# A change to a kernel

A Trainium2 kernel in Tile. Each change is traced through the code before it is run; then its result is given, and at the end why.

## The inputs

The reference program's inputs, by name, type and shape:

~~~text
x: float32 [16, 1024, 256]
adj: int32 [1024, 1024]
L0_gnn_mlp1_w: float32 [256, 512]
L0_gnn_mlp1_b: float32 [512]
L0_gnn_mlp2_w: float32 [512, 256]
L0_gnn_mlp2_b: float32 [256]
L0_gnn_W_fc: float32 [512, 512]
L0_gnn_a_fc: float32 [1024, 1]
L0_gnn_W_hand: float32 [256, 256]
L0_gnn_a_hand: float32 [512, 1]
L1_gnn_W: float32 [256, 256]
L1_gnn_a: float32 [512, 1]
~~~

## The kernel

This version passes the check below. Parts that the changes do not touch are left out, as marked.

~~~python
from contextlib import ExitStack
import concourse.bass as bass
import concourse.tile as tile
from concourse import mybir
from concourse._compat import with_exitstack
from concourse.masks import make_identity
F32 = mybir.dt.float32
BF16 = mybir.dt.bfloat16
I32 = mybir.dt.int32
U8 = mybir.dt.uint8
AF = mybir.ActivationFunctionType
OP = mybir.AluOpType
AX = mybir.AxisListType
PSUM = bass.MemoryType.PSUM
P = 128
HALF = 512
BIG = 1.0e30
EPS = 1e-5
SLOPE_A = 0.2
SLOPE_B = 0.01
from functools import partial
# ... lines 22 to 25 left out
def fast_path(ctx: ExitStack, tc: tile.TileContext, alarm, x, adj, w1, b1, w2, b2, w_fc, a_fc,
              w_hand, a_hand, w_l1, a_l1, out):
    nc = tc.nc
    NB, N, F = x.shape
    H = w1.shape[1]
    NT = N // P
    FC = F // P
    HC = H // P
    NH = N // HALF
    TH = HALF // P
    R = H + 2
    K = H + 1
    const = ctx.enter_context(tc.tile_pool(name="const", bufs=1))
    big = ctx.enter_context(tc.tile_pool(name="big", bufs=1))
    work = ctx.enter_context(tc.tile_pool(name="work", bufs=2))
    small = ctx.enter_context(tc.tile_pool(name="small", bufs=3))
# ... lines 42 to 47 left out
    def bc_psum(name):
        return psum.tile([P, NH * HALF], F32, tag="bc", name=name, bufs=1)
    def load_x(b, name):
        xt = big.tile([P, NT, F], F32, tag="x", name=f"{name}_{b}", bufs=3)
        nc.sync.dma_start(xt, x[b].rearrange("(t p) f -> p t f", p=P))
        return xt
    x_first = load_x(0, "xn")
    ident = const.tile([P, P], F32, name="ident")
    make_identity(nc, ident)
    ident16 = const.tile([P, P], BF16, name="ident16")
    nc.vector.tensor_copy(ident16, ident)
# ... lines 59 to 64 left out
    nc.gpsimd.affine_select(out=upto, in_=upto, pattern=[[1, P]], compare_op=OP.is_ge, fill=0.0,
                            base=0, channel_multiplier=-1)
    after = const.tile([P, P], F32, name="after")
    nc.vector.tensor_scalar(after, upto, -1.0, 1.0, op0=OP.mult, op1=OP.add)
    w1_sb = const.tile([P, FC, H], F32, name="w1_sb")
    nc.sync.dma_start(w1_sb, w1.rearrange("(c p) h -> p c h", p=P))
    b1_sb = const.tile([P, HC], F32, name="b1_sb")
    nc.sync.dma_start(b1_sb, b1.rearrange("(c p) -> p c", p=P))
    b2_sb = const.tile([P, FC], F32, name="b2_sb")
# ... lines 74 to 76 left out
    def attention_weight(src, vec, kc, fo, parts, name):
        per = fo // parts
        extra = 2 // parts
        lo = 0 if parts == 2 else extra
        t = const.tile([P, kc, parts, per + extra], F32, name=name)
        for g in range(parts):
            nc.sync.dma_start(
                t[:, :, g, lo:lo + per],
# ... lines 85 to 87 left out
        for s in range(2):
            col = t[:, :, s, per] if parts == 2 else t[:, :, 0, s]
            for c in range(kc):
                acc = small.tile([P, 2], F32, tag="wacc", name="wacc")
                for g in range(parts):
                    junk = work.tile([P, HALF], F32, tag="e1", name="wjunk")
                    nc.vector.scalar_tensor_tensor(
                        junk[:, :per], t[:, c, g, lo:lo + per], 1.0,
                        a_bc[:, s, g * per:(g + 1) * per], op0=OP.mult, op1=OP.mult,
# ... lines 97 to 102 left out
    wfc_sb = attention_weight(w_fc, a_fc, HC, H, 2, "wfc_sb")
    w2_sb = const.tile([P, HC, F], F32, name="w2_sb")
    nc.sync.dma_start(w2_sb, w2.rearrange("(c p) o -> p c o", p=P))
    wh_sb = attention_weight(w_hand, a_hand, FC, F, 1, "wh_sb")
    wl_sb = attention_weight(w_l1, a_l1, FC, F, 1, "wl_sb")
    ones = const.tile([P, 1], F32, name="ones")
    nc.vector.memset(ones, 1.0)
    b2_less = const.tile([P, FC], F32, name="b2_less")
    for c in range(FC):
        ps = tr_psum(f"b2_ps_{c}")
        for kc in range(HC):
            nc.tensor.matmul(ps[:, 0:1], lhsT=w2_sb[:, kc, c * P:(c + 1) * P], rhs=ones,
                             start=(kc == 0), stop=(kc == HC - 1))
        nc.vector.tensor_sub(b2_less[:, c:c + 1], b2_sb[:, c:c + 1], ps[:, 0:1])
    sorted_d = [nc.dram_tensor(f"sorted{k}", [N, R], F32, kind="Internal").ap() for k in range(2)]
    fine_d = [dram.tile([N + 1, 2 * K], F32, name=f"fine{k}") for k in range(2)]
    coarse_d = [dram.tile([P + 1, 2 * K], F32, name=f"coarse{k}") for k in range(2)]
    zero = work.tile([1, K], F32, tag="carry", name="zero", bufs=2)
    nc.vector.memset(zero, 0.0)
    for k in range(2):
        for s in range(2):
            nc.sync.dma_start(fine_d[k][N:N + 1, s * K:(s + 1) * K], zero)
            nc.sync.dma_start(coarse_d[k][s * P:s * P + 1, s * K:(s + 1) * K], zero)
# ... lines 126 to 128 left out
    def build_masks(t):
        a_t = work.tile([P, N], I32, tag="rows", name=f"adj_{t}")
        nc.sync.dma_start(a_t, adj[t * P:(t + 1) * P, :])
        valid = work.tile([P, N], BF16, tag="e1", name=f"valid_{t}")
# ... lines 133 to 136 left out
        nc.vector.tensor_scalar(low[:, 1:2], low[:, 1:2], 0.5, None, op0=OP.subtract)
# ... lines 138 to 149 left out
    NQ = N // PAIR
    ATT = 8
    def at(lo, hi, steps):
        for i, step in enumerate(steps):
            table.append((lo + (hi - lo) * i / len(steps), len(table), step))
    def wait_for(later, earlier, reason):
        tc.add_manual_dep(later.ins, earlier.ins.name,
                          mybir.DependencyInfo(mybir.DependencyClass.Sync,
                                               mybir.DependencyReason.DATA), reason=reason)
    def cols(t2d, first=0, n=None):
        n = t2d.shape[1] if n is None else n
        return [t2d[:, first + u:first + u + 1] for u in range(n)]
    def row_broadcast(dst, col):
        for u in range(len(col)):
            nc.tensor.transpose(dst[:, u * P:(u + 1) * P], col[u].to_broadcast([P, P]), ident)
    class Norm:
# ... lines 166 to 171 stand in the diff
                                     name=f"mv{self.name}")
                self.rstd = small.tile([P, NT], F32, tag="rstd", name=f"rstd{self.name}")
            st = small.tile([P, nc.vector.BN_STATS_DIM], F32, tag="stats", name="stats")
            nc.vector.bn_stats(st, self.get_x()[:, t, :])
            nc.vector.bn_aggr(self.mv[:, t, :], st)
        def root(self, h):
# ... lines 178 to 203 stand in the diff
        return range(h * TH, (h + 1) * TH)
    class Masked:
        def __init__(self, get_hT, w_sb, slope, b, which):
            self.get_hT, self.w_sb, self.slope, self.name = get_hT, w_sb, slope, f"{which}_{b}"
            self.hm = None
            self.att = {}
            self.out = {}
        def project(self, t):
            if self.hm is None:
                self.hm = big.tile([P, NT, 2 + F + 1], F32, tag="hm", name=f"hm{self.name}",
                                   bufs=2)
                nc.gpsimd.memset(self.hm[:, :, 2 + F:], 1.0)
            ps = mm_psum(f"p{self.name}_{t}")
            hT = self.get_hT()
            for c in range(FC):
                nc.tensor.matmul(ps[:, :2 + F], lhsT=hT[:, c, t * P:(t + 1) * P],
                                 rhs=self.w_sb[:, c, 0, :], start=(c == 0), stop=(c == FC - 1))
            nc.scalar.copy(self.hm[:, t, :2 + F], ps[:, :2 + F])
        def extremes(self):
# ... lines 223 to 226 left out
        def vectors(self):
# ... lines 228 to 236 left out
            nc.vector.tensor_scalar(top[:, 2:3], top[:, 0:1], slope - 1.0, None, op0=OP.mult)
            nc.vector.tensor_scalar(top[:, 3:4], top[:, 0:1], -slope, None, op0=OP.mult)
            nc.vector.scalar_tensor_tensor(trouble[:, 1:2], top[:, 0:1], top[:, 1:2],
                                           trouble[:, 1:2], op0=OP.subtract, op1=OP.max)
            self.qwd = qwd = small.tile([P, 3, NT], F32, tag="qwd", name=f"qwd{self.name}")
            nc.scalar.activation(qwd[:, 0, :], g, AF.Exp, scale=slope - 1.0)
            nc.scalar.activation(qwd[:, 1, :], f2, AF.Exp, bias=top[:, 2:3], scale=1.0 - slope)
            nc.scalar.activation(qwd[:, 2, :], f2, AF.Exp, bias=top[:, 3:4], scale=slope)
            nc.vector.tensor_scalar_max(qwd[:, 1, :], qwd[:, 1, :], W_MIN)
            nc.vector.tensor_scalar_max(qwd[:, 2, :], qwd[:, 2, :], D_MIN)
        def row(self):
            rows_ps = bc_psum(f"rowsps{self.name}")
            row_broadcast(rows_ps, cols(self.qwd[:, 0, :]))
            self.rows = work.tile([P, N], F32, tag="rows", name=f"rows{self.name}")
            nc.scalar.copy(self.rows, rows_ps)
        def scale(self, j):
            nc.scalar.activation(self.hm[:, j, 2:], self.hm[:, j, 2:], AF.Copy,
                                 scale=self.qwd[:, 2, j:j + 1])
        def weight(self, q, j):
            a_t = big.tile([P, PAIR], F32, tag="att", name=f"att{self.name}_{q}_{j}", bufs=ATT)
            nc.vector.scalar_tensor_tensor(a_t, self.rows[:, q * PAIR:(q + 1) * PAIR],
                                           self.qwd[:, 1, j:j + 1],
                                           edge[:, j, q * PAIR:(q + 1) * PAIR], op0=OP.max,
                                           op1=OP.mult)
# ... lines 261 to 268 left out
    class Gnn0(Masked):
        def finish(self, t, o_nat):
            ps, name = self.out[t], f"{self.name}_{t}"
            rec = small.tile([P, 1], F32, tag="rec1", name=f"rec{name}")
            nc.vector.reciprocal(rec, ps[:, F:F + 1])
            e = self.e = work.tile([P, F], F32, tag="e2", name=f"e{name}")
            nc.vector.tensor_scalar(e, ps[:, :F], rec, 0.0, op0=OP.mult, op1=OP.min)
            pos = work.tile([P, F], F32, tag="e1", name=f"pos{name}")
            nc.scalar.activation(pos, ps[:, :F], AF.Relu, scale=rec)
            nc.scalar.activation(e, e, AF.Exp)
            nc.scalar.activation(e, e, AF.Exp, bias=neg1)
            nc.gpsimd.tensor_add(pos, pos, o_nat[:, t, :])
            nc.gpsimd.tensor_add(e, e, pos)
            self.out[t] = e
        def update(self, t, xt):
# ... lines 284 to 296 stand in the diff
    class Dense:
        def __init__(self, b):
            self.b = b
            self.resT = self.h_nat = self.oT = self.o_nat = None
            self.hps = {}
            self.writers, self.readers = [], []
            self.parts = {}
            self.got = {}
        def mlp1(self, h, c, hT):
            if self.resT is None:
                self.resT = big.tile([P, HC, N], F32, tag="resT", name=f"resT_{self.b}", bufs=2)
            ps = mm_psum(f"m1_{self.b}_{h}_{c}")
            for kc in range(FC):
                nc.tensor.matmul(ps, lhsT=w1_sb[:, kc, c * P:(c + 1) * P],
                                 rhs=hT[:, kc, h * HALF:(h + 1) * HALF],
                                 start=(kc == 0), stop=(kc == FC - 1))
            nc.scalar.activation(self.resT[:, c, h * HALF:(h + 1) * HALF], ps, AF.Relu,
                                 bias=b1_sb[:, c:c + 1])
        def project(self, t, g):
# ... lines 316 to 320 left out
            for kc in range(HC):
                nc.tensor.matmul(ps[:, :F + 1], lhsT=self.resT[:, kc, t * P:(t + 1) * P],
                                 rhs=wfc_sb[:, kc, g, :], start=(kc == 0), stop=(kc == HC - 1))
# ... lines 324 to 327 left out
        def row(self):
# ... lines 329 to 334 left out
            self.r2 = work.tile([P, N], F32, tag="rows", name=f"r2_{b}")
# ... lines 336 to 340 left out
            nc.vector.tensor_scalar(self.top[:, 1:2], self.top[:, 0:1], -1.0, None, op0=OP.mult)
            nc.vector.tensor_scalar(self.top[:, 2:3], self.top[:, 0:1], -SLOPE_A, None,
                                    op0=OP.mult)
            self.ranks = small.tile([P, 3, NT], F32, tag="rank", name=f"rank_{b}")
            nc.gpsimd.memset(self.ranks[:, 0, :], 0.0)
            self.place = small.tile([P, NT], I32, tag="place", name=f"place_{b}")
        def rank(self, t):
            r2, rank = self.r2, self.ranks
            s = self.fs[:, 1, t:t + 1]
            junk = work.tile([P, N], U8, tag="junk", name=f"junk_{self.b}_{t}", bufs=1)
            if t:
                nc.vector.tensor_scalar(junk[:, :t * P], r2[:, :t * P], s, None, op0=OP.is_le,
                                        op1=OP.add, accum_out=rank[:, 0, t:t + 1])
            nc.vector.tensor_scalar(junk[:, t * P:], r2[:, t * P:], s, None, op0=OP.is_lt,
                                    op1=OP.add, accum_out=rank[:, 1, t:t + 1])
            nc.vector.scalar_tensor_tensor(junk[:, t * P:(t + 1) * P], r2[:, t * P:(t + 1) * P], s,
                                           after, op0=OP.is_equal, op1=OP.mult,
                                           accum_out=rank[:, 2, t:t + 1])
            nc.vector.scalar_tensor_tensor(self.place[:, t:t + 1], rank[:, 0, t:t + 1],
                                           rank[:, 1, t:t + 1], rank[:, 2, t:t + 1], op0=OP.add,
                                           op1=OP.add)
        def scatter(self, t):
# ... lines 363 to 366 left out
            if self.b >= 2:
                for reader in dense[self.b - 2].readers:
                    wait_for(made, reader, "the buffer is read")
            for other in self.writers:
                tc.declare_no_dep(made.ins, other.ins, query=mybir.DependencyQuery.ANY_SYNC,
                                  reason="distinct rows")
            self.writers.append(made)
        def query(self):
# ... lines 375 to 377 left out
            nc.scalar.activation(self.q, self.q, AF.Exp, scale=SLOPE_A - 1.0)
            self.signs = small.tile([P, NT], F32, tag="signs", name=f"signs_{self.b}")
        def sign(self, t):
            junk = work.tile([P, N], mybir.dt.int8, tag="junk2", name=f"junk2_{self.b}_{t}",
# ... lines 382 to 384 left out
        def count(self):
            self.k = k = small.tile([P, 2, NT], I32, tag="k", name=f"k_{self.b}")
            nc.vector.tensor_scalar(k[:, 0, :], self.signs, -0.5, N / 2, op0=OP.mult, op1=OP.add)
            nc.vector.tensor_scalar(k[:, 1, :], k[:, 0, :], 3, None, op0=OP.arith_shift_right)
        def read_sorted(self):
            self.xs = big.tile([P, NT, R], F32, tag="seq", name=f"xs_{self.b}", bufs=2)
            rows = sorted_d[self.b % 2].rearrange("(p r) f -> p r f", p=P)
            for h in range(2):
                reader = nc.sync.dma_start(self.xs[:, half(h)], rows[:, half(h)])
# ... lines 394 to 396 left out
        def sums_begin(self):
            b = self.b
            self.bd = small.tile([P, 2, NT], F32, tag="bd", name=f"bd_{b}")
            self.tt = big.tile([P, NT, K], F32, tag="seq", name=f"tt_{b}", bufs=2)
            self.all_t = work.tile([P, K], F32, tag="part", name=f"all_{b}")
            nc.gpsimd.memset(self.tt[:, 0, :], 0.0)
        def sums_weights(self, h):
            f2 = self.xs[:, half(h), K]
            nc.scalar.activation(self.bd[:, 1, half(h)], f2, AF.Exp, bias=self.top[:, 2:3],
                                 scale=SLOPE_A)
            nc.scalar.activation(self.bd[:, 0, half(h)], f2, AF.Exp, bias=self.top[:, 1:2],
                                 scale=1.0)
        def sum_before(self, r):
            xs, bd, tt = self.xs, self.bd, self.tt
            if r == 0:
                nc.vector.tensor_scalar(tt[:, 1, :], xs[:, 0, :K], bd[:, 1, 0:1], None, op0=OP.mult)
            else:
                nc.vector.scalar_tensor_tensor(tt[:, r + 1, :] if r + 1 < NT else self.all_t,
                                               xs[:, r, :K], bd[:, 1, r:r + 1], tt[:, r, :],
                                               op0=OP.mult, op1=OP.add)
        def write_before(self):
            nc.sync.dma_start(fine_d[self.b % 2][:N, :K].rearrange("(p r) f -> p r f", p=P),
                              self.tt)
        def sum_behind(self, r):
            xs, bd = self.xs, self.bd
            if r == NT - 1:
                nc.vector.tensor_scalar(xs[:, r, :K], xs[:, r, :K], bd[:, 0, r:r + 1], None,
                                        op0=OP.mult)
            else:
                nc.vector.scalar_tensor_tensor(xs[:, r, :K], xs[:, r, :K], bd[:, 0, r:r + 1],
                                               xs[:, r + 1, :K], op0=OP.mult, op1=OP.add)
        def write_behind(self):
            nc.sync.dma_start(fine_d[self.b % 2][:N, K:].rearrange("(p r) f -> p r f", p=P),
                              self.xs[:, :, :K])
        def carry(self, s):
            lhsT, total = ((upto, self.all_t), (after, self.xs[:, 0, :]))[s]
            carry = work.tile([P, K], F32, tag="carry", name=f"carry_{self.b}_{s}", bufs=2)
            for lo, n in ((0, F + 1), (F + 1, F)):
                ps = mm_psum(f"carry_{self.b}_{s}_{lo}")
                nc.tensor.matmul(ps[:, :n], lhsT=lhsT, rhs=total[:, lo:lo + n], start=True,
                                 stop=True)
                nc.scalar.copy(carry[:, lo:lo + n], ps[:, :n])
            coarse = coarse_d[self.b % 2]
            nc.sync.dma_start(coarse[:P, K:] if s else coarse[1:P + 1, :K], carry)
        def gather(self, h, coarse, u):
            if h not in self.got:
                self.got[h] = big.tile([P, TH, 2 * K], F32, tag="seq", name=f"got_{self.b}_{h}",
                                       bufs=2)
            t = h * TH + u
            nc.gpsimd.indirect_dma_start(
                out=self.got[h][:, u, :], out_offset=None,
                in_=(coarse_d if coarse else fine_d)[self.b % 2][:, :],
                in_offset=bass.IndirectOffsetOnAxis(ap=self.k[:, coarse, t:t + 1], axis=0),
                **({"compute_op": OP.add} if coarse else {}))
        def share(self, h):
            got = self.got[h]
            qh = self.q[:, h * TH:(h + 1) * TH]
            self.den = den = small.tile([P, 2, TH], F32, tag="den", name=f"den_{self.b}_{h}")
            nc.vector.tensor_mul(den[:, 0, :], got[:, :, F], qh)
            nc.vector.tensor_add(den[:, 0, :], den[:, 0, :], got[:, :, K + F])
            nc.vector.reciprocal(den[:, 0, :], den[:, 0, :])
            nc.vector.tensor_mul(den[:, 1, :], den[:, 0, :], qh)
        def mean(self, h, u):
# ... lines 460 to 466 stand in the diff
            ps = tr_psum(f"hpT_{self.b}_{h}_{c}")
            lo = c * P + (c >= HC // 2)
            for u in range(TH):
                nc.tensor.transpose(ps[:, u * P:(u + 1) * P], self.hps[h, u][:, lo:lo + P], ident)
            e = work.tile([P, HALF], F32, tag="e2", name=f"e_{self.b}_{h}_{c}")
            nc.vector.tensor_scalar_min(e, ps, 0.0)
            nc.scalar.activation(e, e, AF.Exp)
            nc.scalar.activation(e, e, AF.Exp, bias=neg1)
            self.parts[h, c] = ps, e
        def merge_end(self, h, c):
            ps, e = self.parts.pop((h, c))
            dst = self.resT[:, c, h * HALF:(h + 1) * HALF]
            nc.vector.scalar_tensor_tensor(e, ps, 0.0, e, op0=OP.max, op1=OP.add)
            nc.gpsimd.tensor_add(dst, dst, e)
        def mlp2(self, h, c):
            if self.oT is None:
                self.oT = big.tile([P, FC, N], F32, tag="hT", name=f"oT_{self.b}", bufs=2)
            ps = mm_psum(f"m2_{self.b}_{h}_{c}")
            for kc in range(HC):
                nc.tensor.matmul(ps, lhsT=w2_sb[:, kc, c * P:(c + 1) * P],
                                 rhs=self.resT[:, kc, h * HALF:(h + 1) * HALF],
                                 start=(kc == 0), stop=(kc == HC - 1))
            nc.scalar.activation(self.oT[:, c, h * HALF:(h + 1) * HALF], ps, AF.Relu,
                                 bias=b2_less[:, c:c + 1])
        def natural(self, q):
            if self.o_nat is None:
                self.o_nat = big.tile([P, NT, F], F32, tag="onat", name=f"onat_{self.b}", bufs=1)
            ps = tr_psum(f"on_{self.b}_{q}")
            for u in range(2):
                for c in range(FC):
                    t = 2 * q + u
                    nc.tensor.transpose(ps[:, u * F + c * P:u * F + (c + 1) * P],
# ... lines 499 to 505 stand in the diff
    def load_first(b):
        xn[b] = load_x(b, "xn")
    def load_again(b):
        xs[b] = load_x(b, "x")
    for b in range(NB):
        dense[b] = Dense(b)
        norm1[b] = Norm(lambda b=b: xn[b], b, 0)
        norm2[b] = Norm(lambda b=b: xs[b], b, 1)
        gnn0[b] = Gnn0(lambda b=b: dense[b].oT, wh_sb, SLOPE_A, b, "a")
        gnn1[b] = Gnn1(lambda b=b: norm2[b].hT, wl_sb, SLOPE_B, b, "b")
    def each(f, *ranges):
        out = [()]
        for r in ranges:
            out = [o + (i,) for o in out for i in r]
# ... lines 520 to 574 stand in the diff
        m, n = gnn0[b], norm2[b]
        at(t0 + 1.9, t0 + 1.9, [m.vectors])
        at(t0 + 6, t0 + 6, [m.row])
        at(t0 + 6.5, t0 + 12, each(m.scale, range(NT)))
        weights(m, 0, t0 + 8, t0 + 13)
        at(t0 + 3, t0 + 3, [partial(load_again, b)])
        at(t0 + 4, t0 + 15, each(dense[b].natural, range(NT // 2)))
        at(t0 + 17, t0 + 45, each(m.product, range(NQ), range(NT)))
        for q in range(1, NQ):
            weights(m, q, t0 + 11.5 + 7 * q, t0 + 18 + 7 * q)
        for t in range(NT):
            lo = t0 + 24.2 + 7 * (t // 2) + 0.6 * (t % 2)
            at(lo, lo, [lambda t=t: m.finish(t, dense[b].o_nat)])
            at(lo + 3.6, lo + 3.6, [lambda t=t: m.update(t, xs[b])])
            at(lo + 7, lo + 7, [partial(n.stats, t)])
        for h in range(NH):
# ... lines 591 to 629 stand in the diff
        masked_first(base, b)
        second_norm(base, b)
        masked_second(base + PERIOD, b)
        if b + 1 < NB:
            dense_begin(base, b + 1)
# ... lines 635 to 645 stand in the diff
    with tc.manual_schedule(engines={engine.PE, engine.DVE, engine.Activation, engine.SP}):
        for _, _, step in sorted(table, key=lambda entry: entry[:2]):
            traced = nc.cur_bb.bb.instructions
            n = len(traced)
            step()
            is_scatter = getattr(step, "func", None) in scatter_steps
            for ins in traced[n:]:
                if ins.engine != engine.Pool:
                    continue
                before = [] if last is None else [last]
                if is_scatter:
                    scatters.append(ins)
                else:
                    before, scatters, last = before + scatters, [], ins
                for other in before:
                    tc.add_manual_dep(ins, other.name,
# ... lines 662 to 671 left out
def general_path(ctx: ExitStack, tc: tile.TileContext, x, adj, w1, b1, w2, b2, w_fc, a_fc,
                  w_hand, a_hand, w_l1, a_l1, out):
    nc = tc.nc
    NB, N, F = x.shape
    H = w1.shape[1]
    NT = N // P
    FC = F // P
    HC = H // P
    NH = N // HALF
    TH = HALF // P
    const = ctx.enter_context(tc.tile_pool(name="const", bufs=1))
    big = ctx.enter_context(tc.tile_pool(name="big", bufs=1))
    work = ctx.enter_context(tc.tile_pool(name="work", bufs=2))
    small = ctx.enter_context(tc.tile_pool(name="small", bufs=3))
# ... lines 686 to 690 left out
    def bc_psum(name):
        return psum.tile([P, NH, HALF], F32, tag="bc", name=name, bufs=1)
    def load_x(b):
        xt = big.tile([P, NT, F], F32, tag="x", name=f"x_{b}", bufs=2)
        nc.sync.dma_start(xt, x[b].rearrange("(t p) f -> p t f", p=P))
        return xt
    x_next = load_x(0)
    ident = const.tile([P, P], F32, name="ident")
    make_identity(nc, ident)
    ident16 = const.tile([P, P], BF16, name="ident16")
    nc.vector.tensor_copy(ident16, ident)
# ... lines 702 to 707 left out
    w1_sb = const.tile([P, FC, H], F32, name="w1_sb")
    nc.sync.dma_start(w1_sb, w1.rearrange("(c p) h -> p c h", p=P))
    b1_sb = const.tile([P, HC], F32, name="b1_sb")
    nc.sync.dma_start(b1_sb, b1.rearrange("(c p) -> p c", p=P))
    b2_sb = const.tile([P, FC], F32, name="b2_sb")
# ... lines 713 to 715 left out
    def attention_weight(src, vec, kc, fo, parts, first, name):
        per = fo // parts
# ... lines 718 to 724 left out
        for s in range(2):
            col = t[:, :, s, 0] if parts == 2 else t[:, :, 0, s]
            for c in range(kc):
                acc = small.tile([P, 2], F32, tag="wacc", name="wacc")
                for g in range(parts):
                    junk = work.tile([P, HALF], F32, tag="w", name="wjunk")
                    nc.vector.scalar_tensor_tensor(
                        junk[:, :per], t[:, c, g, first:], 1.0,
                        a_bc[:, s, g * per:(g + 1) * per], op0=OP.mult, op1=OP.mult,
# ... lines 734 to 739 left out
    wfc_sb = attention_weight(w_fc, a_fc, HC, H, 2, 1, "wfc_sb")
    w2_sb = const.tile([P, HC, F], F32, name="w2_sb")
    nc.sync.dma_start(w2_sb, w2.rearrange("(c p) o -> p c o", p=P))
    wh_sb = attention_weight(w_hand, a_hand, FC, F, 1, 2, "wh_sb")
    wl_sb = attention_weight(w_l1, a_l1, FC, F, 1, 2, "wl_sb")
# ... lines 745 to 747 left out
    def build_masks(t):
        for h in range(NH):
            a_t = work.tile([P, HALF], I32, tag="w", name="adj_t")
            nc.sync.dma_start(a_t, adj[t * P:(t + 1) * P, h * HALF:(h + 1) * HALF])
            for k, cmp in enumerate((OP.is_gt, OP.not_equal)):
                nc.vector.tensor_scalar(valid[k][:, t, h * HALF:(h + 1) * HALF], a_t, 0.0, None,
                                        op0=cmp)
        for k in range(2):
            some = small.tile([P, 1], F32, tag="some", name="some")
            nc.vector.tensor_reduce(some, valid[k][:, t, :], AX.X, OP.max)
            nc.vector.tensor_scalar(empty[k][:, t:t + 1], some, 1.0, BIG, op0=OP.subtract,
                                    op1=OP.mult)
            miss = work.tile([P, N], BF16, tag="e1", name="miss")
            nc.vector.tensor_scalar(miss, valid[k][:, t, :], 0.0, some, op0=OP.is_equal,
                                    op1=OP.mult)
# ... lines 763 to 766 left out
    def norm_transpose(xt, b, which):
        stats = small.tile([P, NT, nc.vector.BN_STATS_DIM], F32, tag="stats", name="stats")
        mv = small.tile([P, NT, nc.vector.BN_AGGR_DIM], F32, tag="mv", name="mv")
        for t in range(NT):
            nc.vector.bn_stats(stats[:, t, :], xt[:, t, :])
            nc.vector.bn_aggr(mv[:, t, :], stats[:, t, :])
        rstd = small.tile([P, NT], F32, tag="rstd", name="rstd")
        nc.gpsimd.tensor_scalar_add(rstd, mv[:, :, 1], EPS)
        nc.gpsimd.tensor_tensor(rstd, rstd, power, OP.pow)
        hT = big.tile([P, FC, N], F32, tag="hT", name=f"hT{which}_{b}", bufs=2)
        for h in range(NH):
            ps = [tr_psum(f"nt{which}_{b}_{h}_{c}") for c in range(FC)]
            for u in range(TH):
                t = h * TH + u
                hn = work.tile([P, F], F32, tag="hn", name=f"hn{which}_{b}_{t}")
                nc.vector.tensor_scalar(hn, xt[:, t, :], mv[:, t, 0:1], rstd[:, t:t + 1],
                                        op0=OP.subtract, op1=OP.mult)
                for c in range(FC):
                    nc.tensor.transpose(ps[c][:, u * P:(u + 1) * P], hn[:, c * P:(c + 1) * P], ident)
            for c in range(FC):
                nc.scalar.activation(hT[:, c, h * HALF:(h + 1) * HALF], ps[c], AF.Relu)
        return hT
    def row_broadcast(dst, col):
        for u in range(len(col)):
            nc.tensor.transpose(dst[:, u * P:(u + 1) * P], col[u].to_broadcast([P, P]), ident)
# ... lines 792 to 794 left out
    def dense_attention(h_nat, b, resT):
# ... lines 796 to 801 left out
        nc.vector.tensor_scalar(top[:, 1:2], top[:, 0:1], -1.0, None, op0=OP.mult)
        nc.vector.tensor_scalar(top[:, 2:3], top[:, 0:1], -SLOPE_A, None, op0=OP.mult)
        bd = small.tile([P, 2, NT], F32, tag="bd", name=f"bd_{b}")
        nc.scalar.activation(bd[:, 0, :], f2, AF.Exp, bias=top[:, 1:2], scale=1.0)
        nc.scalar.activation(bd[:, 1, :], f2, AF.Exp, bias=top[:, 2:3], scale=SLOPE_A)
# ... lines 807 to 809 left out
        nc.vector.scalar_tensor_tensor(m, s, SLOPE_A, s, op0=OP.mult, op1=OP.max)
        ac = small.tile([P, 2, NT], F32, tag="ac", name=f"ac_{b}")
        nc.vector.tensor_sub(ac[:, 0, :], s, m)
        nc.vector.scalar_tensor_tensor(ac[:, 1, :], s, SLOPE_A, m, op0=OP.mult, op1=OP.subtract)
        nc.scalar.activation(ac, ac, AF.Exp)
        for h in range(NH):
            rows_ps = bc_psum(f"rows_{b}_{h}")
            row_broadcast(rows_ps[:, 0, :], cols(ac[:, 0, :], h * TH, TH))
            row_broadcast(rows_ps[:, 1, :], cols(ac[:, 1, :], h * TH, TH))
            rows = work.tile([P, 2, HALF], F32, tag="rows", name=f"rowsd_{b}_{h}")
            nc.scalar.copy(rows, rows_ps)
            att = []
            part = work.tile([P, HALF], F32, tag="part", name=f"part_{b}_{h}", bufs=1)
            for j in range(NT):
                w = work.tile([P, HALF], F32, tag="w", name=f"wd_{b}_{h}_{j}")
                nc.scalar.activation(w, rows[:, 1, :], AF.Copy, scale=bd[:, 1, j:j + 1])
                a_t = big.tile([P, HALF], F32, tag="att", name=f"attd_{b}_{h}_{j}", bufs=16)
                nc.vector.scalar_tensor_tensor(a_t, rows[:, 0, :], bd[:, 0, j:j + 1], w,
                                               op0=OP.mult, op1=OP.max)
# ... lines 829 to 834 left out
            def products(c):
                accs[c] = mm_psum(f"acc_{b}_{h}_{c}")
                lo = 1 + (c % 2) * P
                for j in range(NT):
                    nc.tensor.matmul(accs[c], lhsT=h_nat[:, j, c // 2, lo:lo + P], rhs=att[j],
# ... lines 840 to 842 left out
            for u in range(TH):
                nc.tensor.matmul(sums[:, u:u + 1], lhsT=part[:, u * P:(u + 1) * P], rhs=ones,
                                 start=True, stop=True)
            rec = small.tile([P, TH], F32, tag="rec", name=f"rec_{b}_{h}")
            nc.vector.reciprocal(rec, sums[:, :TH])
            inv_ps = tr_psum(f"invps_{b}_{h}")
            row_broadcast(inv_ps, cols(rec))
            inv = work.tile([P, HALF], F32, tag="inv", name=f"inv_{b}_{h}", bufs=1)
            nc.scalar.copy(inv, inv_ps)
            for c in range(HC):
# ... lines 853 to 855 left out
                hp = work.tile([P, HALF], F32, tag="e1", name=f"hp_{b}_{h}_{c}")
                nc.vector.tensor_mul(hp, accs[c], inv)
                e = work.tile([P, HALF], F32, tag="e2", name=f"e_{b}_{h}_{c}")
                nc.vector.tensor_scalar_min(e, hp, 0.0)
                nc.scalar.activation(e, e, AF.Exp)
                nc.scalar.activation(e, e, AF.Exp, bias=neg1)
                nc.vector.scalar_tensor_tensor(dst, hp, 0.0, dst, op0=OP.max, op1=OP.add)
                nc.vector.scalar_tensor_tensor(dst, e, -1.0, dst, op0=OP.add, op1=OP.add)
    def project(hT, w_sb, kc, name):
# ... lines 865 to 873 left out
    def masked_attention(hm, k, slope, name, finish):
# ... lines 875 to 880 left out
        nc.vector.tensor_scalar(lift[:, 1:2], lift[:, 0:1], -1.0, 1.0, op0=OP.mult, op1=OP.add)
        g = work.tile([P, N], F32, tag="g", name=f"g_{name}", bufs=1)
        nc.scalar.activation(g, r2f, AF.Identity, bias=lift[:, 1:2])
        mx = small.tile([P, NT], F32, tag="mx", name=f"mx_{name}")
        for t in range(NT):
            junk = work.tile([P, N], BF16, tag="junk", name=f"junk_{name}_{t}", bufs=1)
            nc.vector.tensor_tensor_reduce(junk, valid[k][:, t, :], g, 1.0, 0.0, OP.mult, OP.max,
                                           accum_out=mx[:, t:t + 1])
        s = small.tile([P, NT], F32, tag="s", name=f"sm_{name}")
        nc.vector.scalar_tensor_tensor(s, mx, lift[:, 1:2], empty[k], op0=OP.subtract, op1=OP.add)
        nc.vector.tensor_add(s, s, f1)
        m = small.tile([P, NT], F32, tag="m", name=f"mm_{name}")
        nc.vector.scalar_tensor_tensor(m, s, slope, s, op0=OP.mult, op1=OP.max)
        uv = small.tile([P, 2, NT], F32, tag="ac", name=f"uv_{name}")
        nc.vector.tensor_sub(uv[:, 0, :], f1, m)
        nc.vector.scalar_tensor_tensor(uv[:, 1, :], f1, slope, m, op0=OP.mult, op1=OP.subtract)
        sf2 = small.tile([P, NT], F32, tag="sf2", name=f"sf2_{name}")
        nc.vector.tensor_scalar_mul(sf2, f2, slope)
        for h in range(NH):
            rows_ps = bc_psum(f"rowsps_{name}_{h}")
            row_broadcast(rows_ps[:, 0, :], cols(uv[:, 0, :], h * TH, TH))
            row_broadcast(rows_ps[:, 1, :], cols(uv[:, 1, :], h * TH, TH))
            rows = work.tile([P, 2, HALF], F32, tag="rows", name=f"rows_{name}_{h}")
            nc.scalar.copy(rows, rows_ps)
            att = []
            for j in range(NT):
                w = work.tile([P, HALF], F32, tag="w", name=f"w_{name}_{h}_{j}")
# ... lines 908 to 911 left out
                nc.vector.scalar_tensor_tensor(a_t, masked[k][:, j, h * HALF:(h + 1) * HALF], -BIG,
                                               a_t, op0=OP.mult, op1=OP.min)
                nc.scalar.activation(a_t, a_t, AF.Exp)
                att.append(a_t)
            for u in range(TH):
# ... lines 917 to 920 left out
                finish(h * TH + u, ps)
    def mlp1(hT, b):
        resT = big.tile([P, HC, N], F32, tag="resT", name=f"resT_{b}", bufs=1)
        for h in range(NH):
            for c in range(HC):
                ps = mm_psum(f"m1_{b}_{h}_{c}")
                for kc in range(FC):
                    nc.tensor.matmul(ps, lhsT=w1_sb[:, kc, c * P:(c + 1) * P],
                                     rhs=hT[:, kc, h * HALF:(h + 1) * HALF],
                                     start=(kc == 0), stop=(kc == FC - 1))
# ... lines 931 to 935 left out
    def project_fc(resT, h_nat, b, tiles):
        for t in tiles:
            for g in range(2):
                ps = mm_psum(f"h_{b}_{t}_{g}")
                for kc in range(HC):
                    nc.tensor.matmul(ps[:, :F + 1], lhsT=resT[:, kc, t * P:(t + 1) * P],
                                     rhs=wfc_sb[:, kc, g, :], start=(kc == 0), stop=(kc == HC - 1))
                nc.scalar.copy(h_nat[:, t, g, :], ps[:, :F + 1])
    def mlp2(resT, b):
        oT = big.tile([P, FC, N], F32, tag="hT", name=f"oT_{b}", bufs=2)
        for h in range(NH):
            for c in range(FC):
                ps = mm_psum(f"m2_{b}_{h}_{c}")
                for kc in range(HC):
                    nc.tensor.matmul(ps, lhsT=w2_sb[:, kc, c * P:(c + 1) * P],
                                     rhs=resT[:, kc, h * HALF:(h + 1) * HALF],
                                     start=(kc == 0), stop=(kc == HC - 1))
                nc.scalar.activation(oT[:, c, h * HALF:(h + 1) * HALF], ps, AF.Relu,
                                     bias=b2_sb[:, c:c + 1])
        hm = project(oT, wh_sb, FC, f"hm0_{b}")
        o_nat = big.tile([P, NT, F], F32, tag="onat", name=f"onat_{b}", bufs=1)
        for q in range(NT // 2):
            ps = tr_psum(f"on_{b}_{q}")
            for u in range(2):
                for c in range(FC):
                    t = 2 * q + u
                    nc.tensor.transpose(ps[:, u * F + c * P:u * F + (c + 1) * P],
                                        oT[:, c, t * P:(t + 1) * P], ident)
# ... lines 964 to 966 left out
    def finish_gnn0(xt, o_nat, b):
        def finish(t, ps):
            rec = small.tile([P, 1], F32, tag="rec1", name=f"rec0_{b}_{t}")
            nc.vector.reciprocal(rec, ps[:, F:F + 1])
            e = work.tile([P, F], F32, tag="e2", name=f"e0_{b}_{t}")
            nc.vector.tensor_scalar(e, ps[:, :F], rec, 0.0, op0=OP.mult, op1=OP.min)
            pos = work.tile([P, F], F32, tag="e1", name=f"pos_{b}_{t}")
            nc.scalar.activation(pos, ps[:, :F], AF.Relu, scale=rec)
            nc.scalar.activation(e, e, AF.Exp)
            nc.scalar.activation(e, e, AF.Exp, bias=neg1)
            nc.gpsimd.tensor_add(pos, pos, o_nat[:, t, :])
            nc.gpsimd.tensor_add(e, e, pos)
            nc.vector.scalar_tensor_tensor(xt[:, t, :], e, 0.0, xt[:, t, :], op0=OP.max, op1=OP.add)
        return finish
    def finish_gnn1(xt, b):
        def finish(t, ps):
            rec = small.tile([P, 1], F32, tag="rec1", name=f"rec1_{b}_{t}")
            nc.vector.reciprocal(rec, ps[:, F:F + 1])
            r = work.tile([P, F], F32, tag="e1", name=f"r_{b}_{t}")
            nc.scalar.activation(r, ps[:, :F], AF.Relu, scale=rec)
            nc.gpsimd.tensor_add(xt[:, t, :], xt[:, t, :], r)
            if t % TH == TH - 1:
                t0 = t - TH + 1
                nc.sync.dma_start(out[b, t0 * P:(t + 1) * P, :].rearrange("(t p) f -> p t f", p=P),
                                  xt[:, t0:t + 1, :])
        return finish
# ... lines 993 to 995 left out
    for b in range(NB):
        xt, more = x_next, b + 1 < NB
# ... lines 998 to 1000 left out
        if b == 0:
            for t in range(NT):
                build_masks(t)
        hm, o_nat = mlp2(resT, b)
        if more:
            resT = mlp1(norm_transpose(x_next, b + 1, 0), b + 1)
        masked_attention(hm, 0, SLOPE_A, f"a_{b}", finish_gnn0(xt, o_nat, b))
# ... lines 1008 to 1010 left out
        hm = project(norm_transpose(xt, b, 1), wl_sb, FC, f"hm1_{b}")
        if more:
            project_fc(resT, h_nat, b + 1, range(NT // 2, NT))
        masked_attention(hm, 1, SLOPE_B, f"b_{b}", finish_gnn1(xt, b))
def two_layer_gat(tc, *args):
    nc = tc.nc
    with tc.tile_pool(name="alarm", bufs=1) as pool:
# ... lines 1018 to 1040 left out
~~~

## The check

Each version is built for the chip and then run in the instruction-level simulator with its race detector on. The run must end, and the outputs must be finite and agree with the reference within bounds. A version can fail by a data race, a semaphore race, a deadlock, NaN or inf, wrong values, a read of memory that it has not written, or a refusal by the build. The simulator fills memory that was never written with NaN and refuses most reads of bytes that still belong to an earlier tile. Tile gives a tile its slot at its first write; tiles of one tag take their slots in the order in which the code first writes them, while other ready work may be reordered; a deadlock over slots is found when the kernel is built. The race detector takes semaphore waits and drains, with what follows from them, as order. Queue order serves between TensorE's matmuls and transposes, except in the row-tile case below; on another engine it does not order a compute instruction's write after an earlier compute instruction's read, whatever the distance. It also counts as data races, when nothing orders them, two engines on one PSUM bank and 32-partition quadrant, reads included; two matmuls from different row tiles of one tiling mode into one bank and quadrant; and two Pool instructions in which different Q7 cores both read or both write the same 16 partitions, the cores being counted from each operand's start partition. A wait on an engine's compute instruction covers its earlier compute instructions. Most reads of SBUF or PSUM bytes last written under another tensor's name are refused, padding included.

## Change 1, to the kernel above

~~~diff
--- before.py
+++ after.py
@@ -166,6 +166,7 @@
         def __init__(self, get_x, b, which):
             self.get_x, self.name = get_x, f"{which}_{b}"
             self.mv = self.hT = None
+            self.hn = {}
         def stats(self, t):
             if self.mv is None:
                 self.mv = small.tile([P, NT, nc.vector.BN_AGGR_DIM], F32, tag="mv",
@@ -178,26 +179,28 @@
             r = self.rstd[:, h * TH:(h + 1) * TH]
             nc.gpsimd.tensor_scalar_add(r, self.mv[:, h * TH:(h + 1) * TH, 1], EPS)
             nc.gpsimd.tensor_tensor(r, r, power[:, :TH], OP.pow)
+        def center(self, t):
+            hn = self.hn[t] = work.tile([P, F], F32, tag="hn", name=f"hn{self.name}_{t}", bufs=TH)
+            nc.vector.tensor_scalar(hn, self.get_x()[:, t, :], self.mv[:, t, 0:1],
+                                    self.rstd[:, t:t + 1], op0=OP.subtract, op1=OP.mult)
         def turn(self, t):
             h, u = divmod(t, TH)
             if self.hT is None:
                 self.hT = big.tile([P, FC, N], F32, tag="hT", name=f"hT{self.name}", bufs=2)
             if u == 0:
                 self.ps = [tr_psum(f"nt{self.name}_{h}_{c}") for c in range(FC)]
-            hn = work.tile([P, F], F32, tag="hn", name=f"hn{self.name}_{t}")
-            nc.vector.tensor_scalar(hn, self.get_x()[:, t, :], self.mv[:, t, 0:1],
-                                    self.rstd[:, t:t + 1], op0=OP.subtract, op1=OP.mult)
             for c in range(FC):
-                nc.tensor.transpose(self.ps[c][:, u * P:(u + 1) * P], hn[:, c * P:(c + 1) * P],
-                                    ident)
+                nc.tensor.transpose(self.ps[c][:, u * P:(u + 1) * P],
+                                    self.hn[t][:, c * P:(c + 1) * P], ident)
             if u == TH - 1:
                 for c in range(FC):
                     nc.scalar.activation(self.hT[:, c, h * HALF:(h + 1) * HALF], self.ps[c],
                                          AF.Relu)
         def stats_steps(self, h):
             return [partial(self.stats, t) for t in tiles(h)] + [partial(self.root, h)]
-        def turn_steps(self, h):
-            return [partial(self.turn, t) for t in tiles(h)]
+        def turn_at(self, t0, h, ahead=2.5):
+            at(t0 - ahead, t0 - ahead + 1.6, [partial(self.center, t) for t in tiles(h)])
+            at(t0, t0 + 0.1, [partial(self.turn, t) for t in tiles(h)])
     def half(h):
         return slice(h * TH, (h + 1) * TH)
     def tiles(h):
@@ -284,13 +287,15 @@
             nc.vector.scalar_tensor_tensor(xt[:, t, :], self.out[t], 0.0, xt[:, t, :], op0=OP.max,
                                            op1=OP.add)
     class Gnn1(Masked):
-        def finish(self, t, xt, b):
+        def finish(self, t):
             ps = self.out[t]
             rec = small.tile([P, 1], F32, tag="rec1", name=f"rec{self.name}_{t}")
             nc.vector.reciprocal(rec, ps[:, F:F + 1])
             r = work.tile([P, F], F32, tag="e1", name=f"r{self.name}_{t}")
             nc.scalar.activation(r, ps[:, :F], AF.Relu, scale=rec)
-            nc.vector.tensor_add(xt[:, t, :], xt[:, t, :], r)
+            self.out[t] = r
+        def update(self, t, xt):
+            nc.vector.tensor_add(xt[:, t, :], xt[:, t, :], self.out[t])
         def store(self, h, xt, b):
             nc.sync.dma_start(out[b, h * HALF:(h + 1) * HALF, :].rearrange("(t p) f -> p t f", p=P),
                               xt[:, h * TH:(h + 1) * TH, :])
@@ -460,7 +465,7 @@
             got, den, name = self.got[h], self.den, f"{self.b}_{h}_{u}"
             part = work.tile([P, K], F32, tag="part", name=f"part_{name}")
             nc.scalar.activation(part, got[:, u, :K], AF.Copy, scale=den[:, 1, u:u + 1])
-            hp = self.hps[h, u] = work.tile([P, K], F32, tag="hp", name=f"hp_{name}", bufs=TH)
+            hp = self.hps[h, u] = work.tile([P, K], F32, tag="hp", name=f"hp_{name}", bufs=2 * TH)
             nc.vector.scalar_tensor_tensor(hp, got[:, u, K:], den[:, 0, u:u + 1], part,
                                            op0=OP.mult, op1=OP.add)
         def merge(self, h, c):
@@ -499,7 +504,7 @@
                                         self.oT[:, c, t * P:(t + 1) * P], ident)
             nc.scalar.activation(self.o_nat[:, 2 * q:2 * q + 2, :],
                                  ps.rearrange("p (u f) -> p u f", u=2), AF.Identity, bias=neg1)
-    PERIOD = 136.0
+    PERIOD = 142.0
     xn = {0: x_first}
     xs = {}
     norm1, norm2, dense, gnn0, gnn1 = {}, {}, {}, {}, {}
@@ -520,55 +525,52 @@
         return [partial(f, *o) for o in out]
     def first_norm(t0, b):
         n = norm1[b]
-        at(t0 - 30, t0 - 26, n.stats_steps(0))
-        at(t0 - 26, t0 - 22, n.stats_steps(1))
-        at(t0 - 6.5, t0 - 6.2, n.turn_steps(0))
-        at(t0 - 2.5, t0 - 2.2, n.turn_steps(1))
+        at(t0 - 38, t0 - 34, n.stats_steps(0))
+        at(t0 - 30, t0 - 26, n.stats_steps(1))
+        n.turn_at(t0 - 5, 0)
+        n.turn_at(t0 - 0.6, 1)
     def first_mlp(lo, hi, b):
         d = dense[b]
         at(lo, hi, [lambda h=h, c=c: d.mlp1(h, c, norm1[b].hT)
                     for h in range(NH) for c in range(HC)])
-    def dense_rows(spans, b):
-        steps = [partial(dense[b].project, t, 1) for t in range(NT)]
-        for lo, hi, n in spans:
-            at(lo, hi, steps[:n])
-            steps = steps[n:]
+    def dense_rows(lo, hi, b):
+        at(lo, hi, [partial(dense[b].project, t, 1) for t in range(NT)])
     def dense_begin(t0, b):
         d = dense[b]
-        at(t0 - 2, t0 - 2, [d.row])
-        at(t0 + 0, t0 + 15, [partial(d.project, t, 0) for t in range(NT)])
-        at(t0 + 0.5, t0 + 17, each(d.rank, range(NT)))
+        at(t0 - 24, t0 - 24, [d.row])
+        at(t0 - 22, t0 - 6, each(d.rank, range(NT)))
+        at(t0 + 0, t0 + 16, [partial(d.project, t, 0) for t in range(NT)])
         scatter_steps.append(d.scatter)
         at(t0 + 2.1, t0 + 18.1, each(scatter_steps[-1], range(NT)))
-        at(t0 + 18, t0 + 18, [d.query])
+        at(t0 + 16.5, t0 + 16.5, [d.query])
         at(t0 + 19, t0 + 19, [d.read_sorted])
     def dense_sums(t0, b):
         d = dense[b]
-        at(t0 + 20, t0 + 34, each(d.sign, range(NT)))
+        at(t0 + 18, t0 + 32, each(d.sign, range(NT)))
         at(t0 + 19, t0 + 19, [d.sums_begin])
         for h in range(2):
-            at(t0 + 25 + 4 * h, t0 + 25 + 4 * h, [partial(d.sums_weights, h)])
-            at(t0 + 26 + 4 * h, t0 + 30 + 4 * h, each(d.sum_before, tiles(h)))
-        at(t0 + 34, t0 + 34, [d.write_before])
-        at(t0 + 34, t0 + 44, each(d.sum_behind, range(NT - 1, -1, -1)))
-        at(t0 + 44, t0 + 44, [d.write_behind])
+            at(t0 + 27 + 4 * h, t0 + 27 + 4 * h, [partial(d.sums_weights, h)])
+            at(t0 + 28 + 4 * h, t0 + 32 + 4 * h, each(d.sum_before, tiles(h)))
+        at(t0 + 36, t0 + 36, [d.write_before])
+        at(t0 + 36, t0 + 46, each(d.sum_behind, range(NT - 1, -1, -1)))
+        at(t0 + 46, t0 + 46, [d.write_behind])
         at(t0 + 47, t0 + 47, [d.count])
-        at(t0 + 55, t0 + 55, each(d.carry, range(2)))
+        at(t0 + 57, t0 + 57, each(d.carry, range(2)))
     def dense_end(t0, b):
         d, m = dense[b], gnn0[b]
         for h in range(NH):
-            at(t0 + 58 + 4 * h, t0 + 62 + 4 * h, each(d.gather, [h], [0], range(TH)))
-            at(t0 + 70 + 7 * h, t0 + 77 + 7 * h, each(d.gather, [h], [1], range(TH)))
-            lo = t0 + 84 + 9.2 * h
+            at(t0 + 60 + 4 * h, t0 + 64 + 4 * h, each(d.gather, [h], [0], range(TH)))
+            at(t0 + 72 + 7 * h, t0 + 79 + 7 * h, each(d.gather, [h], [1], range(TH)))
+            lo = t0 + 93 + 9.5 * h
             at(lo, lo, [partial(d.share, h)])
             at(lo + 0.1, lo + 3, each(d.mean, [h], range(TH)))
-            at(lo + 3, lo + 11, each(d.merge, [h], range(HC)))
-            at(lo + 5.5, lo + 13.5, each(d.merge_end, [h], range(HC)))
-        at(t0 + 104, t0 + 114.5, each(d.mlp2, range(NH), range(FC))[:3])
-        at(t0 + 118, t0 + 121.5, each(m.project, tiles(0)))
-        at(t0 + 121.5, t0 + 121.5, [partial(d.mlp2, NH - 1, FC - 1)])
-        at(t0 + 130.5, t0 + 134, each(m.project, tiles(1)))
-        at(t0 + 135, t0 + 135, [m.extremes])
+            lo = t0 + 98 + 9.2 * h
+            at(lo, lo + 9.2, each(d.merge, [h], range(HC)))
+            at(lo + 2.5, lo + 11.7, each(d.merge_end, [h], range(HC)))
+        at(t0 + 119, t0 + 133, each(d.mlp2, range(NH), range(FC)))
+        at(t0 + 133, t0 + 136.5, each(m.project, tiles(0)))
+        at(t0 + 137.5, t0 + 141, each(m.project, tiles(1)))
+        at(t0 + 141.5, t0 + 141.5, [m.extremes])
     def weights(m, q, lo, hi):
         at(lo, hi, each(m.weight, [q], range(NT)))
     def masked_first(t0, b):
@@ -591,39 +593,39 @@
             at(t0 + 40 + 15 * h, t0 + 40 + 15 * h, [partial(n.root, h)])
     def second_norm(t0, b):
         n, m = norm2[b], gnn1[b]
-        at(t0 + 61.2, t0 + 61.3, n.turn_steps(0))
-        at(t0 + 73.2, t0 + 73.3, n.turn_steps(1))
-        at(t0 + 73.5, t0 + 80.5, each(m.project, range(NT)))
-        at(t0 + 81.5, t0 + 81.5, [m.extremes])
-        at(t0 + 83, t0 + 83, [m.vectors])
-        at(t0 + 108, t0 + 130, each(m.scale, range(NT)))
+        n.turn_at(t0 + 59.3, 0)
+        n.turn_at(t0 + 73.3, 1)
+        at(t0 + 77, t0 + 84, each(m.project, range(NT)))
+        at(t0 + 84.5, t0 + 84.5, [m.extremes])
+        at(t0 + 86, t0 + 86, [m.vectors])
+        at(t0 + 120, t0 + 130, each(m.scale, range(NT)))
     def masked_second(t0, b):
         m = gnn1[b]
-        at(t0 + 38.5, t0 + 38.5, [m.row])
+        at(t0 + 37.5, t0 + 37.5, [m.row])
         at(t0 + 45, t0 + 73, each(m.product, range(NQ), range(NT)))
         for q in range(NQ):
             weights(m, q, t0 + 39.5 + 7 * q, t0 + 44.9 + 7 * q)
         for t in range(NT):
             lo = t0 + 52.2 + 7 * (t // 2) + 0.6 * (t % 2)
-            at(lo, lo, [lambda t=t: m.finish(t, xs[b], b)])
+            at(lo, lo, [partial(m.finish, t)])
+            at(lo + 1.5, lo + 1.5, [lambda t=t: m.update(t, xs[b])])
         for h in range(NH):
-            at(t0 + 61 + 14 * h, t0 + 61 + 14 * h, [lambda h=h: m.store(h, xs[b], b)])
+            at(t0 + 62 + 14 * h, t0 + 62 + 14 * h, [lambda h=h: m.store(h, xs[b], b)])
     base = -1 * PERIOD
-    first_norm(base - 18, 0)
-    first_mlp(base - 20, base - 20, 0)
-    dense_rows([(base - 19, base - 5, NT)], 0)
+    first_norm(base - 42, 0)
+    first_mlp(base - 41, base - 41, 0)
+    dense_rows(base - 40, base - 26, 0)
     dense_begin(base, 0)
-    at(base - 15, base - 15, [partial(load_first, 1)])
-    first_norm(base + 48, 1)
-    first_mlp(base + 48, base + 62, 1)
-    at(base - 14.8, base - 0.5, each(build_masks, range(TH)))
+    at(base - 39, base - 39, [partial(load_first, 1)])
+    first_norm(base + 55, 1)
+    first_mlp(base + 56, base + 70, 1)
+    at(base - 38, base - 25, each(build_masks, range(TH)))
     at(base + 19.5, base + 25, each(build_masks, range(TH, TH + 2)))
     at(base + 48.2, base + 52, each(build_masks, range(TH + 2, NT)))
     dense_sums(base, 0)
     dense_end(base, 0)
-    at(base + 50, base + 50, [partial(load_first, 2)])
-    dense_rows([(base + 96, base + 104, 4), (base + 114.6, base + 118, 2),
-                (base + 125, base + 128, 2)], 1)
+    at(base + 58, base + 58, [partial(load_first, 2)])
+    dense_rows(base + 99, base + 117, 1)
     first_norm(base + PERIOD, 2)
     for b in range(NB):
         base = b * PERIOD
@@ -635,11 +637,10 @@
             dense_sums(base, b + 1)
             dense_end(base, b + 1)
         if b + 2 < NB:
-            first_mlp(base + 81.6, base + 96, b + 2)
-            dense_rows([(base + 96.1, base + 103.5, 4), (base + 114.6, base + 118, 2),
-                        (base + 125, base + 128, 2)], b + 2)
+            first_mlp(base + 84.1, base + 98, b + 2)
+            dense_rows(base + 99, base + 117.4, b + 2)
         if b + 3 < NB:
-            at(base + 75.5, base + 75.5, [partial(load_first, b + 3)])
+            at(base + 80, base + 80, [partial(load_first, b + 3)])
             first_norm(base + PERIOD, b + 3)
     scatters, last = [], None
     engine = mybir.EngineType
~~~

### Trace

1. The hunks, in order.
- `Norm.__init__`: adds the dict `self.hn`.
- `center` is split out of `turn`. Tag "hn" in pool `work` goes from the default 2 slots to `bufs=TH`, and `turn` reads `self.hn[t]`. `turn_at` replaces `turn_steps`.
- `Gnn1.finish` keeps `r` (tag "e1") in `self.out[t]`. A new `update` adds it into `xt`.
- `mean`: tag "hp" goes from `bufs=TH` to `bufs=2 * TH`.
- `PERIOD` goes from 136 to 142. The times of `first_norm`, `dense_rows`, `dense_begin`, `dense_sums`, `dense_end`, `second_norm`, `masked_second`, the prologue and the loop move. These touch tags "x", "hT", "resT", "rows", "seq", "hm", the PSUM tags and the DRAM scratch.

2. Shapes. `natural` views a PSUM tile as two F-wide parts. `merge` fills the same kind of tile with TH·P = 512 columns, so F = 256. `carry` copies F+1 and F columns of K = H+1, so H = 512, K = 513, R = 514. `count` shifts by 3 and `coarse_d` has P+1 rows, so NT = 8 and N = 1024. HC = 4, FC = 2, TH = 4, NH = 2. `merge` and `merge_end` run over these counts.

3. "hn": is each tile written before `turn` reads it, and do four slots serve? For norm2, half 0: centers run from 56.8 to 58.0 and turns from 59.3 to 59.375. Half 1: centers from 70.8, turns from 73.3. For norm1: centers at t0-7.5 to -6.3 and turns at -5; then centers at -3.1 and turns at -0.6. Each batch of four is read before the next batch starts. `root(1)` of norm2 at 55 precedes the center at 70.8, and stats(7) at 52.8 precedes the root. The order holds.

4. Is "e1" exhausted by the delayed `update`? Tile 0 finishes at 52.2 and updates at 53.7. Tile 1 finishes at 52.8 and updates at 54.3. The next pair starts at 59.2. Two live tiles fit two slots. Tile 3 updates at 61.3 before the store at 62, and tile 7 at 75.3 before the store at 76. `partial(m.finish, t)` matches the new signature.

5. "hT", steady period. norm1[b+2] is written from -4.9 and last read by `mlp1` before 98. oT[b] is read until 15. norm2[b] is written at 59.4 and read until 84. oT[b+1] starts at 119 and norm1[b+3] at 137. At most two are live at once. "resT" for b+2 starts at 84.1, and its old slot (b) was released at -9.

6. "rows": `r2` is written at -24 and ranked from -22. If the hidden body of `sign` reads it, it lives to 30.25. Gnn0's rows live from 6 to 39, and Gnn1's are written at 37.5, after the last sign. In the prologue, `build_masks` ends at base-28.25 and `row` stands at base-24. Two slots suffice.

7. Dense chain. Key projections last run at 115.1, before `row` at 118. Query projections run from 0 to 14, `query` at 16.5 and `sign` from 18. `rank` is complete before the first scatter at 2.1, and scatter t follows project t (2t against 2t+2.1). `count` at 47 comes before the gathers at 60. `carry` at 57 comes before the coarse gathers at 72. "seq": got0 is read to 95.3 and got1 to about 104.8. `dense_rows` starts at 99; the tag of `h_nat` stands in unprinted lines, and got0's slot is free by then in any case.

8. PSUM. Merges are 2.3 apart and each ends 2.5 after it began. Merge c+2 comes 4.6 after merge c, so two tr tiles are live. Half 1's turn ends at 141.475 and `extremes` stands at 141.5. Carries at 57 come after Gnn1's finishes at 52.2 and 52.8, so two product accumulators are live. No added demand appears.

9. "hp" live range: means of half 0 end by 96, and half 0's merges run from 98 to 104.9. Half 1's means begin at 102.6, so more than four tiles are live and the extra slots are used. Do they fit? The growth is 4 × 2080 (2052 padded to 32 bytes) = 8320 bytes, plus 2 × 1024 for "hn": 10368 bytes. That needs a sum.

10. Printed SBUF tags of the fast path, bytes per partition.
- `big`: x 3×8192 = 24576; resT 2×16384 = 32768; hT 2×8192 = 16384; hm 2×8288 = 16576; seq 2×16448 = 32896; att 8×1024 = 8192; onat 8192. Total 139584.
- `const`, its larger tiles: w1 4096, wfc 8224, w2 4096, wh and wl 2080 each, ident 512, ident16 256, upto 512, after 512. Total 22368.
- `work`, new: rows 8192, e1 4096, e2 4096, hn 4096, part 4160, carry 4160, hp 16640, junk 1024, junk2 1024 (taking one slot). Total 47488.

The listed tiles of the three pools sum to 209440.

11. `edge[:, j, q * PAIR:(q + 1) * PAIR]` spans NT × N elements. Its dtype is in left-out lines, but even one byte each gives 8192. The sum becomes 217632, before any tile of `small` and before `h_nat` if that has its own tag. The Trainium skill's SBUF page gives 224 KiB active minus 16 KiB of DMA-descriptor scratch, about 208 KiB = 212992 bytes. The new version is over by at least 4640.

12. The margin is under 5 KiB, so the old version is a cross-check: 217632 − 10368 = 207264. That leaves 5728 bytes for `small`, whose tags are mostly 32 to 96 bytes times three, about 2.5 KiB. So the old one fits under 212992, provided `edge` is one byte wide and `h_nat` shares a printed slot. The spare room is about 3 KiB, far less than 10368. A two-byte `edge` would put even the passing code above 208 KiB, so the one-byte reading is the consistent one.

13. Weighing. The schedule moves hold: slot orders, PSUM counts and producers before readers all close. The one fault met is space: `bufs=2 * TH` on "hp" together with `bufs=TH` on "hn" pushes SBUF past the usable size. It would be met at the build, before any simulation. The remaining doubt is the exact usable limit and the unprinted allocations. The forecast is a refusal by the build for lack of SBUF.

Verdict before the run: the build refuses it (chance of passing: 30 in 100).

### Result

The version was refused by the build.

~~~text
ValueError: Not enough space for pool "work" with 46.375 kb per partition, max_allocated=0 in MemoryType.SB. There was 41.4375 kb per partition left
  Pool allocated at kernel.py:40
  line 1039, in kernel: two_layer_gat(tc, *args)
  line 1018, in two_layer_gat: with tc.tile_pool(name="alarm", bufs=1) as pool:
~~~

## Trying a fix

Steps 9 to 11 found it: `work` asks for 46.375 kb, step 10's 47488 bytes, with 41.4375 left. Returning `hp` to `TH` slots frees 8320 of the 5056 missing bytes and leaves 3264, likely for `small`; half 1's means must then follow `merge(0, 3)` at 104.9.

~~~diff
--- before.py
+++ after.py
@@ -466,5 +466,5 @@
             part = work.tile([P, K], F32, tag="part", name=f"part_{name}")
             nc.scalar.activation(part, got[:, u, :K], AF.Copy, scale=den[:, 1, u:u + 1])
-            hp = self.hps[h, u] = work.tile([P, K], F32, tag="hp", name=f"hp_{name}", bufs=2 * TH)
+            hp = self.hps[h, u] = work.tile([P, K], F32, tag="hp", name=f"hp_{name}", bufs=TH)
             nc.vector.scalar_tensor_tensor(hp, got[:, u, K:], den[:, 0, u:u + 1], part,
                                            op0=OP.mult, op1=OP.add)
@@ -562,5 +562,5 @@
             at(t0 + 60 + 4 * h, t0 + 64 + 4 * h, each(d.gather, [h], [0], range(TH)))
             at(t0 + 72 + 7 * h, t0 + 79 + 7 * h, each(d.gather, [h], [1], range(TH)))
-            lo = t0 + 93 + 9.5 * h
+            lo = t0 + 93 + 11.9 * h
             at(lo, lo, [partial(d.share, h)])
             at(lo + 0.1, lo + 3, each(d.mean, [h], range(TH)))
~~~

`work` falls to 38.25 kb. Half 1's means now stand at 105.0 to 107.175, after the last merge of half 0 at 104.9 and before `merge(1, 0)` at 107.2, so four `hp` slots serve without a cycle. The second half's `got` lives longer, but the next `seq` tiles do not need that slot so soon. `small` has 3264 bytes against roughly 2.7 thousand; its hidden tags and hidden PSUM counts remain the risk. Chance of passing: 77 in 100.

The patched version passed the check.

The run confirms that the patched version builds and passes; it was not run on a chip. The patch cures the fault for the check, giving up the extra `hp` slots and the overlap of half 1's means with half 0's last merges. "frees 8320 of the 5056 missing bytes" is false: 8320 exceeds 5056. `small`'s need, the `seq` sharing and the "must" for half 1's means were guessed: they rest on left-out lines. Cutting `hn` instead would free only 2048 bytes.

## Why change 1 failed

A pool must fit whole in what the earlier allocations leave of a partition; the message states it, and the roughly 208 KiB usable on the Trainium skill's page on SBUF agrees. Before the change, four slots of "hp" and two of "hn" kept `work` at 37120 bytes. With four slots and the times of change 1, the first mean of half 1 would wait for `merge(0, 3)`, which is traced after it. Whether that closes a cycle turns on the slot count of `tr_psum`, in left-out lines, and no run shows it. The `dense_end` line of the patch avoids the question: it puts every half 0 merge before the first mean of half 1.

On a chip. The build refuses this version, so no program exists and nothing reaches a chip.

The trace in hindsight. Steps 9 to 11 decided it. The overrun "by at least 4640" was a lower bound, and the message's figures confirm it.

False in step 5: "released at -9"; the last `mlp2` reading `resT` stands at 129.5, which is -12.5. Also "oT[b] is read until 15"; the last `natural` is at 12.25. Two more ends are loose in the same way: norm2's hT is last read at 83.1 and not 84 (step 5), and Gnn0's rows at 38.2 and not 39 (step 6). Step 6 is also false in "`build_masks` ends at base-28.25": only the first batch does, and two more batches, also using tag "rows", run from base+19.5 and from base+48.2. None of these bears on the result.

Steps 11 and 12 guessed the width of `edge` and the tag of `h_nat`, both in left-out lines. The space left fits one byte and a shared slot: 212992 less step 10's tiles of `big` and `const` and `edge` is 42848, 416 above the message's figure. The total of `small` stays a guess, though the pass of the patched version shows that it fits.

To carry over. When a change raises `bufs` or enlarges tiles in a nearly full SBUF, add the padded slots of that pool and of the others in bytes before tracing the schedule. If a tag is cut back, check that the writes that need its slots again wait only for reads that can run before them.
